# A change to a kernel

A Trainium2 kernel in raw Bass. Each change is traced through the code before it is run; then its result is given, and at the end why.

## The inputs

From the reference program:

~~~python
kernel_name = 'mk_decoder_postln_d1_seqx_r8_d9b96c'
~~~

The reference program's inputs, by name, type and shape:

~~~text
x: float32 [1, 1024, 128]
ctx_1024: float32 [1, 6404, 128]
L0_attn_U: float32 [128, 32]
L0_xattn_Wq: float32 [128, 128]
L0_xattn_bq: float32 [128]
L0_xattn_Wk: float32 [128, 128]
L0_xattn_bk: float32 [128]
L0_xattn_Wv: float32 [128, 128]
L0_xattn_bv: float32 [128]
L0_xattn_Wo: float32 [128, 128]
L0_xattn_bo: float32 [128]
L0_ffn_clip_x: float32 [1]
L0_ffn_clip_down: float32 [1]
L0_ffn_w_gate: float32 [352, 128]
L0_ffn_w_up: float32 [352, 128]
L0_ffn_w_down: float32 [128, 352]
~~~

## The kernel

This version passes the check below. Parts that the changes do not touch are left out, as marked.

~~~python
import math
from contextlib import ExitStack
import concourse.bass as bass
from concourse import mybir
F32 = mybir.dt.float32
BF16 = mybir.dt.bfloat16
I32 = mybir.dt.int32
ALU = mybir.AluOpType
ACT = mybir.ActivationFunctionType
AX = mybir.AxisListType
P = 128
D = 128
R = 32
T = 1024
TQ = T // P
HQ = 512
S = 6404
NT = -(-S // P)
LAST = S - (NT - 1) * P
CT = 3
NC = NT // CT
CK = CT * P
H = 16
DH = D // H
G = 4
NG = H // G
R2 = 2
G2 = G // R2
KR = 59
W2 = P // R2
K_LOAD = 16 * 3 * R2
Q_LOAD = 16 * 4 * R2
Q_FIRST = 16 * 3 * R2
BU = 3
KS = 4
KP = 6
BPC = CT * G // BU
NP = 8
VPC = 4
AHEAD = 5
V_AHEAD = 2 * VPC
DVE_ROWS = 5
PHASES = NG * (T // HQ)
LAST_UNITS = (CT - 1) * G + 1
LAST_BPC = LAST_UNITS // BU
BPP = (NC - 1) * BPC + LAST_BPC
BLOCKS = PHASES * BPP
I = 352
IT = -(-I // P)
ISPANS = [(P, 0, 2), (I - 2 * P, 2, 3)]
EPS = 1e-5
QMAX = 127.0
ROUND = 1.5 * 2.0 ** 23
SCORE_LIMIT = 60.0
X1_DVE = 5
ROUNDED = 1.0 + 2.0 ** -7
SCALE = float(DH) ** -0.5
LOG2E = math.log2(math.e)
QSCALE = SCALE * LOG2E
EW = 512
EH = EW // 2
E_BLOCK = BPC - 2
E_UNITS = NC - 2
EXP2_OFF = 2
EXP2_LEAD = 0x3a8bec00 - EXP2_OFF * 2 ** 23
EXP2 = [9.525652885437012, 28.199888229370117, 45.54460906982422, 132.23011779785156]
E_MIN = -116.0
E_STEPS = 10
E_TAKEN = 4
assert NT == NC * CT and 2 * BPC == NP and NC % KS == 1 and NG % KS == 0 and LAST <= P // G
assert LAST_UNITS % BU == 0 and LAST_BPC == 3 and BLOCKS % NP == 0
def decoder_layer(nc, x, ctx_in, U, Wq, bq, Wk, bk, Wv, bv, Wo, bo, clip_x, clip_down,
                  w_gate, w_up, w_down, out, score_limit=SCORE_LIMIT):
    stack = ExitStack()
    with stack:
        def sb(name, shape, dt=F32):
            return stack.enter_context(nc.sbuf_tensor(name, shape, dt))
        def sem(name):
            return stack.enter_context(nc.semaphore(name))
        k_parts_dram = nc.dram_tensor("k_parts_dram", [NC, 3, P, CK], BF16, kind="Internal")
        q_parts_dram = nc.dram_tensor("q_parts_dram", [2, 3, P, HQ], BF16, kind="Internal")
        shift_dram = nc.dram_tensor("shift_dram", [2, NG, 3, G, HQ], BF16, kind="Internal")
        ps = stack.enter_context(nc.psum_tensor("ps", [P, 8, 512], F32))
        ACC = [6, 7]
        ident = sb("ident", [P, P])
        ident_bf = sb("ident_bf", [P, P], BF16)
        zeros_bf = sb("zeros_bf", [P, 512], BF16)
        ones_row = sb("ones_row", [1, P])
        minus_sel = sb("minus_sel", [P, 1])
        eps_col = sb("eps_col", [P, 1])
        round_col = sb("round_col", [P, 1])
        last_rows = sb("last_rows", [P, G])
        wq_sb = sb("wq_sb", [D, D])
        wk_sb = sb("wk_sb", [D, D])
        wq_turned = sb("wq_turned", [D, D])
        wk_turned = sb("wk_turned", [D, D])
        wv_sb = sb("wv_sb", [D, D])
        wo_sb = sb("wo_sb", [D, D])
        u_sb = sb("u_sb", [D, 4, R])
        bias_cols = sb("bias_cols", [P, 2])
        bv_col = sb("bv_col", [P, 1])
        bv_sq = sb("bv_sq", [P, D])
        bo_bc = sb("bo_bc", [P, D])
        clips = sb("clips", [P, 2])
        sig = sb("sig", [P, 2])
        x_nat = sb("x_nat", [P, TQ, D])
        x_t = sb("x_t", [P, T])
        y_rhs = sb("y_rhs", [P, HQ])
        y_lhs = sb("y_lhs", [P, T])
        neg_n = sb("neg_n", [P, TQ])
        attn_den = sb("attn_den", [P, TQ])
        attn_rden = sb("attn_rden", [P, TQ])
        o_t = sb("o_t", [P, T])
        stats = sb("stats", [P, TQ, 6])
        mean_var = sb("mean_var", [P, TQ, 2])
        rstd = sb("rstd", [P, TQ])
        shift = sb("shift", [P, TQ])
        res = sb("res", [P, TQ, D])
        x1 = sb("x1", [P, TQ, D])
        x1_bo = sb("x1_bo", [P, TQ, D])
        x2 = sb("x2", [P, TQ, D])
        ctx_nat = sb("ctx_nat", [P, 4, CT, D])
        ctx_t = sb("ctx_t", [P, 3, CK])
        bias_rows = sb("bias_rows", [2, D])
        bias_turned = sb("bias_turned", [2, D])
        k_parts = sb("k_parts", [P, KP, 3, CK], BF16)
        q_parts = sb("q_parts", [P, 2, 3, HQ], BF16)
        qr = sb("qr", [P, 2, HQ])
        k_abs = sb("k_abs", [P, NC])
        q_abs = sb("q_abs", [P, 2])
        kq_max = sb("kq_max", [P, 3])
        bound = sb("bound", [1, D])
        flag = sb("flag", [1, 1], I32)
        v_all = sb("v_all", [P, NT, H, DH + 1])
        k_op = sb("k_op", [P, KS, G2, CK], BF16)
        q_op = sb("q_op", [P, 2, G2, HQ], BF16)
        v_op = sb("v_op", [P, 2, CT, G * (DH + 1)])
        probs = sb("probs", [P, NP, BU, 512])
        e_t = sb("e_t", [P, EW])
        e_f = sb("e_f", [P, EW])
        e_u = sb("e_u", [P, EW])
        e_pow = sb("e_pow", [P, EW], I32)
        acc_sb = sb("acc_sb", [P, HQ])
        acc_t = sb("acc_t", [P, HQ // R, R])
        att_rden = sb("att_rden", [P, HQ // R])
# ... lines 146 to 190 left out
        res_ready, var_ready, std_ready, shift_ready = (
            sem("res_ready"), sem("var_ready"), sem("std_ready"), sem("shift_ready"))
        x1_dve, x1_act, x1_turned = sem("x1_dve"), sem("x1_act"), sem("x1_turned")
        x1_t_dve, x1_t_act = sem("x1_t_dve"), sem("x1_t_act")
        q_made, q_hi_ready, q_r_ready, q_mid_ready = (
# ... lines 196 to 222 left out
            def __init__(self, engine, semaphore):
                self.engine, self.semaphore, self.count = engine, semaphore, 0
            def step(self, instruction):
                self.count += 1
                instruction.then_inc(self.semaphore, 1)
                self.engine.wait_ge(self.semaphore, self.count)
# ... lines 229 to 232 left out
        def row_bc(ap):
            v = ap.rearrange("(a n) -> a n", a=1)
            return bass.AP(v.tensor, v.offset, [[0, P], [1, ap.shape[0]]])
        def e_count(ph, c):
            return ph * E_UNITS + max(c - 1, 0) + 1
        def e_low(ap):
            return ap.bitcast(mybir.dt.int16).rearrange("p (t w) -> p t w", w=2)[:, :, 0]
        def turn_bank(n):
            return 4 if n <= TQ or n % 2 == 0 else 0
        def k_bank(n):
            return 5 if n <= TQ or n % 2 == 0 else 1
        def v_bank(n):
            return 6 if n <= TQ or n % 2 == 0 else 7
        def before(n):
            return n - 1 if n <= TQ else n - 2
        def by_dve(n):
            return n < TQ and n % 2 == 1
        def wait_values_copied(engine, n):
            if by_dve(n):
                engine.wait_ge(v_ready_dve, sum(by_dve(i) for i in range(n + 1)))
            else:
                engine.wait_ge(v_ready_act, sum(not by_dve(i) for i in range(n + 1)))
# ... lines 255 to 269 left out
        Q_PARTS = ((0, 3), (24, 3), (48, 1), (56, 3))
        def load_q(sp, slot, half, group_rows, group, signal, counter=None, count=None, only=None,
                   shifts=True):
# ... lines 273 to 333 left out
        def general_shift_pe(pe):
            pe.sem_inc(g_scores_done, 1)
            pe.sem_inc(g_turned, 1)
            with pe.Fori(0, 2 * NG) as n:
                with pe.Fori(0, NC) as c:
# ... lines 339 to 367 left out
            def store_k(n):
                sp.wait_ge(k_parts_ready, n + 1)
                sp.dma_start(k_parts_dram[n].rearrange("a p t -> p a t"), k_parts[:, n % KP]
                             ).then_inc(k_parts_written[n % KP], 16)
            def store_q(half):
                sp.wait_ge(q_parts_ready[half], 1)
                sp.dma_start(q_parts_dram[half].rearrange("a p t -> p a t"), q_parts[:, half]
                             ).then_inc(q_parts_written[half], 16)
# ... lines 376 to 412 left out
            sp.wait_ge(q_parts_written[1], 16)
            def all_written():
                for slot in range(KP):
                    sp.wait_ge(k_parts_written[slot], 16 * len(range(slot, NC, KP)))
            sp.wait_ge(flag_ready, 1)
            with sp.If(sp.value_load(flag[0:1, 0:1]) > 0):
                all_written()
                sp.wait_ge(k_loaded[1], K_LOAD)
                sp.wait_ge(q_first_loaded, Q_FIRST)
                general_shift_sp(sp)
                sp.wait_ge(shift_written, 48 * 2 * NG)
                load_q(sp, 0, 0, slice(0, 32), 0, g_q_loaded, g_turned, 2 * NG + 1)
                load_k(sp, 1, 1, slice(0, 32), g_k_loaded, g_scores_done, 2 * NG * NC * G + 1)
            all_written()
            for ph in range(PHASES):
                half, g = divmod(ph, NG)
                f0 = ph * BPP
                def load(slot, before, chunk, group):
                    load_k(sp, slot, chunk, slice(32 * group, 32 * group + 32), k_loaded[slot],
                           scores_done, before + AHEAD)
                after = (g + 1) % NG
                for c in range(KS, NC):
                    load((ph + c) % KS, f0 + (c - KS + 1) * BPC, c, g)
                    if c - KS < 2 * len(Q_PARTS) and ph < PHASES - 1:
                        load_q(sp, 1 - ph % 2, (ph + 1) // NG, slice(32 * after, 32 * after + 32), after,
                               q_loaded[1 - ph % 2], only=c - KS)
                if ph < PHASES - 1:
                    for k in range(KS):
                        done = BPP if k == KS - 1 else (NC - KS + k + 1) * BPC
                        load((ph + 1 + k) % KS, f0 + done, k, after)
                if ph:
                    half, g = divmod(ph - 1, NG)
                    sp.wait_ge(att_ready, ph)
                    for k in range(G):
                        sp.dma_start(o_t[32 * g + DH * k:32 * g + DH * k + DH, HQ * half:HQ * half + HQ],
                                     att_rows[32 * k:32 * k + DH, :]).then_inc(o_written, 16)
            sp.wait_ge(dve_tail, TAIL_OUT)
            sp.dma_start(out_rows[:, 0:DVE_ROWS, :], res[:, 0:DVE_ROWS, :]).then_inc(out_written, 16)
            sp.wait_ge(out_written, 32)
        @block.gpsimd
        def _(pool):
            chain = Chain(pool, pool_step)
            chain.step(pool.memset(ident[:], 0.0))
            pool.affine_select(out=ident[:], in_=ident[:], compare_op=ALU.not_equal, fill=1.0, base=0,
                               pattern=[[-1, P]], channel_multiplier=1).then_inc(ident_ready, 1)
            pool.memset(eps_col[:], EPS)
            pool.memset(round_col[:], ROUND)
            chain.step(pool.memset(last_rows[:], 1.0))
            pool.wait_ge(w_loaded, W_LOADS)
            for w, turned in ((wk_sb, wk_turned), (bias_rows, bias_turned)):
                for r in range(R2):
                    to = turned[:].rearrange("p (g r d i) -> p g r d i", g=NG, r=R2, i=G2)[:, :, r]
                    of = w[:].rearrange("p (g i r d) -> p g r d i", g=NG, r=R2, i=G2)[:, :, r]
                    pool.tensor_copy(to, of).then_inc(w_turned, 1)
            chain.step(pool.tensor_scalar(wq_sb[:], wq_sb[:], QSCALE, None, ALU.mult))
            for r in range(R2):
                pool.tensor_copy(
                    wq_turned[:].rearrange("p (g r d i) -> p g r d i", g=NG, r=R2, i=G2)[:, :, r],
                    wq_sb[:].rearrange("p (g i r d) -> p g r d i", g=NG, r=R2, i=G2)[:, :, r]
                    ).then_inc(w_turned, 1)
            chain.step(pool.affine_select(out=last_rows[:], in_=last_rows[:], compare_op=ALU.is_ge,
                                          fill=0.0, base=LAST - P // G, pattern=[[-(P // G), G]],
                                          channel_multiplier=1))
            chain.step(pool.affine_select(out=last_rows[:], in_=last_rows[:], compare_op=ALU.is_ge,
                                          fill=0.0, base=P // G - 1, pattern=[[P // G, G]],
                                          channel_multiplier=-1))
            pool.memset(ones_sq[:], 1.0).then_inc(probs_ready, 2)
            pool.memset(v_all[:, :, :, DH:DH + 1], 1.0)
            def lower_parts(n):
                pool.wait_ge(k_r_ready, n + 1)
                pool.tensor_copy(k_parts[:, n % KP, 1, :], kr[:, n % 4, :]).then_inc(k_mid_ready, 1)
                pool.wait_ge(k_mid_ready, n + 1)
                pool.tensor_tensor(k_parts[:, n % KP, 2, :], kr[:, n % 4, :], k_parts[:, n % KP, 1, :],
                                   ALU.subtract).then_inc(k_parts_ready, 1)
            lower_parts(0)
            chain.step(pool.memset(k_op[:], 1.0))
            lower_parts(1)
            pool.tensor_copy(ident_bf[:], ident[:])
            pool.memset(ones_row[:], 1.0)
            pool.memset(q_op[:], 0.0).then_inc(consts_ready, 1)
            for n in range(2, NC - 2):
                lower_parts(n)
            pool.wait_ge(q_r_ready, 2)
            pool.tensor_copy(q_parts[:, 1, 1, :], qr[:, 1, :]).then_inc(q_mid_ready, 1)
            pool.wait_ge(q_mid_ready, 2)
            pool.tensor_tensor(q_parts[:, 1, 2, :], qr[:, 1, :], q_parts[:, 1, 1, :], ALU.subtract
                               ).then_inc(q_parts_ready[1], 1)
            lower_parts(NC - 2)
            lower_parts(NC - 1)
            pool.wait_ge(bo_ready, 1)
            pool.wait_ge(x1_dve, 2)
            pool.wait_ge(x1_act, 1)
            pool.tensor_tensor(
                x1_bo[:], x1[:],
                bass.AP(bo_bc[:].tensor, bo_bc[:].offset, [list(bo_bc[:].ap[0]), [0, TQ], [1, D]]),
                ALU.add).then_inc(x1_bo_ready, 1)
            wait_values_copied(pool, NC - 1)
            wait_values_copied(pool, NC - 2)
            pool.tensor_tensor(v_all[:, NT - 1].rearrange("p (g k) d -> p g k d", k=G),
                               v_all[:, NT - 1].rearrange("p (g k) d -> p g k d", k=G),
                               bass.AP(last_rows[:].tensor, last_rows[:].offset,
                                       [list(last_rows[:].ap[0]), [0, NG], [1, G], [0, DH + 1]]),
                               ALU.mult).then_inc(v_ready, 1)
            def stage(slot, m, tile, head):
                pool.wait_ge(v_ready, 1)
                pool.wait_ge(values_done, m * VPC + VPC)
                pool.tensor_copy(
                    v_op[:, slot].rearrange("p j (h d) -> p j h d", h=G),
                    v_all[:, bass.ds(tile, CT), head:head + G, :]).then_inc(v_staged, 1)
            def powers(ph, c):
                pool.wait_ge(e_step, E_STEPS * (e_count(ph, c) - 1) + 2)
                pool.tensor_scalar(e_pow[:], e_low(e_t[:]), float(2 ** 23), float(EXP2_LEAD),
                                   ALU.mult, ALU.add).then_inc(e_pow_ready, 1)
            for ph in range(PHASES):
                for c in range(NC):
                    m = ph * NC + c
                    stage(m % 2, m, c * CT, ph % NG * G)
                    if c != 1 and c < NC - 1:
                        powers(ph, c)
        @block.scalar
        def _(act):
            chain = Chain(act, act_step)
            act.dma_start(u_sb[:], bass.AP(U.tensor, U.offset, [[R, D], [0, 4], [1, R]])
                          ).then_inc(u_loaded, 16)
            act.dma_start(wk_sb[:], Wk).then_inc(w_loaded, 16)
            act.dma_start(bias_rows[0:1, :], bk.rearrange("(a n) -> a n", a=1)).then_inc(w_loaded, 16)
            act.dma_start(bias_rows[1:2, :], bq.rearrange("(a n) -> a n", a=1)).then_inc(w_loaded, 16)
            act.dma_start(wv_sb[:], Wv).then_inc(w_loaded, 16)
            act.dma_start(wq_sb[:], Wq).then_inc(w_loaded, 16)
            act.preload_act_table(ACT.Exp)
            act.wait_ge(x_turned, 2)
            act.activation(x_t[:, HQ:T], ps[:, 1, :], ACT.Copy).then_inc(x_t_act, 1)
            act.wait_ge(y_made, 1)
            act.activation(y_rhs[R:2 * R, :], ps[R:2 * R, 2, :], ACT.Square)
            act.wait_ge(y_made, 2)
            act.activation(y_rhs[3 * R:P, :], ps[3 * R:P, 3, :], ACT.Square).then_inc(y_ready_act, 1)
            def turn_ctx(n):
                act.wait_ge(ctx_turned, n + 1)
                if n >= 3:
                    act.wait_ge(v_projected, n - 2)
                act.activation(ctx_t[:, n % 3, :], ps[:, turn_bank(n), 0:CK], ACT.Copy
                               ).then_inc(ctx_t_ready, 1)
            def first_part(n):
                act.wait_ge(k_projected, n + 1)
                if n == 0:
                    act.wait_ge(bias_ready, 1)
                if n >= KP:
                    act.wait_ge(k_parts_written[n % KP], 16 * (n // KP))
                    act.wait_ge(k_abs_ready, n - KP + 1)
                act.activation(k_parts[:, n % KP, 0, :], ps[:, k_bank(n), 0:CK], ACT.Identity,
                               bias=bias_cols[:, 0:1]).then_inc(k_hi_ready, 1)
            def copy_values(n):
                act.wait_ge(v_projected, n + 1)
                act.activation(v_all[:, n * CT:n * CT + CT, :, 0:DH],
                               ps[:, v_bank(n), 0:CK].rearrange("p (j h d) -> p j h d", j=CT, d=DH),
                               ACT.Copy).then_inc(v_ready_act, 1)
            turn_ctx(0)
            act.wait_ge(neg_n_ready, 1)
            for j in range(TQ):
                act.wait_ge(dist_done, j + 1)
                act.activation(attn_e[:, j, :], ps[:, 0:2, :], ACT.Exp,
                               bias=neg_n[:, j:j + 1], scale=2.0,
                               accum_out=attn_den[:, j:j + 1]).then_inc(attn_e_ready, 1)
                first_part(j)
                if j % 2 == 0:
                    copy_values(j)
                turn_ctx(j + 1)
            act.preload_act_table(ACT.Sqrt)
            act.wait_ge(attn_o_done, 1)
            act.activation(o_t[:, 0:HQ], ps[:, 2, :], ACT.Copy).then_inc(o_t_act, 1)
            turn_ctx(9)
            first_part(8)
            copy_values(8)
            turn_ctx(10)
            first_part(9)
            copy_values(9)
            turn_ctx(11)
            first_part(10)
            turn_ctx(12)
            copy_values(10)
            act.wait_ge(var_ready, 1)
            act.activation(rstd[:], mean_var[:, :, 1], ACT.Sqrt, bias=eps_col[:]).then_inc(std_ready, 1)
            act.wait_ge(shift_ready, 1)
            for j in range(X1_DVE, TQ):
                last = act.activation(x1[:, j, :], res[:, j, :], ACT.Identity,
                                      scale=rstd[:, j:j + 1], bias=shift[:, j:j + 1])
            last.then_inc(x1_act, 1)
# ... lines 600 to 605 left out
            def first_query_part(half):
                act.wait_ge(q_made, half + 1)
                act.activation(q_parts[:, half, 0, :], ps[:, 2 + half, :], ACT.Identity,
                               bias=bias_cols[:, 1:2]).then_inc(q_hi_ready, 1)
# ... lines 610 to 627 left out
            def exponentials(b, count, columns=BU * 512):
                act.wait_ge(scores_done, count)
                bank = BU * (b % 2)
                act.activation(probs[:, b % NP].rearrange("p u t -> p (u t)")[:, 0:columns],
                               ps[:, bank:bank + BU, :].rearrange("p u t -> p (u t)")[:, 0:columns],
                               ACT.Exp, scale=1.0 / LOG2E).then_inc(probs_ready, 1)
            def shared(s):
                return BU * 512 - EW if s == E_BLOCK else BU * 512
# ... lines 636 to 650 left out
            def norm(signal, target):
                act.wait_ge(dve_tail, signal)
                for j in range(DVE_ROWS, TQ):
                    last = act.activation(target[:, j, :], res[:, j, :], ACT.Identity,
                                          scale=rstd[:, j:j + 1], bias=shift[:, j:j + 1])
                return last
# ... lines 657 to 680 left out
        def spread(dve, js):
            for j in js:
                last = dve.bn_stats(stats[:, j, :], res[:, j, :])
            return last
        def moments(dve):
            for j in range(TQ):
                last = dve.bn_aggr(mean_var[:, j, :], stats[:, j, :])
            return last
        def normalise(dve, target, js):
            for j in js:
                last = dve.tensor_scalar(target[:, j, :], res[:, j, :], mean_var[:, j, 0:1],
                                         rstd[:, j:j + 1], ALU.subtract, ALU.mult)
            return last
        @block.vector
        def _(dve):
# ... lines 696 to 713 left out
            dve.wait_ge(n_made, 1)
            dve.tensor_copy(neg_n[:, 0:4], ps[:, 6, 0:4])
            dve.tensor_copy(neg_n[:, 4:TQ], ps[:, 7, 4:TQ]).then_inc(neg_n_ready, 1)
            dve.tensor_copy(y_lhs[0:R, HQ:T], ps[0:R, 3, :])
            dve.tensor_copy(y_lhs[2 * R:3 * R, HQ:T], ps[2 * R:3 * R, 3, :]).then_inc(y_ready_dve, 1)
            def second_part(n):
                dve.wait_ge(k_hi_ready, n + 1)
                if n >= 4:
                    dve.wait_ge(k_parts_ready, n - 3)
                dve.scalar_tensor_tensor(out=kr[:, n % 4, :], in0=ps[:, k_bank(n), 0:CK],
                                         scalar=bias_cols[:, 0:1], in1=k_parts[:, n % KP, 0, :],
                                         op0=ALU.add, op1=ALU.subtract).then_inc(k_r_ready, 1)
            def absolute(n):
                dve.wait_ge(k_hi_ready, n + 1)
                dve.tensor_reduce(k_abs[:, n:n + 1], k_parts[:, n % KP, 0, :], AX.X, ALU.max,
                                  apply_absolute_value=True).then_inc(k_abs_ready, 1)
            def copy_values(n):
                dve.wait_ge(v_projected, n + 1)
                dve.tensor_copy(v_all[:, n * CT:n * CT + CT, :, 0:DH],
                                ps[:, v_bank(n), 0:CK].rearrange("p (j h d) -> p j h d", j=CT, d=DH)
                                ).then_inc(v_ready_dve, 1)
            each = [(w_gu[0:rows, n, i, :], w_gu_inv[0:rows, n, i:i + 1], w_gu_q[0:rows, n, i, :])
                    for rows, a, b in ISPANS for i in range(a, b) for n in range(2)]
            each.append((w_dn[:], w_dn_s[:, 2:3], w_dn_q[:]))
            def ffn_weights(part):
                if part == 0:
                    dve.wait_ge(ffn_w_loaded, FFN_LOADS)
                    for rows, a, b in ISPANS:
                        dve.tensor_reduce(w_gu_max[0:rows, :, a:b], w_gu[0:rows, :, a:b, :], AX.X, ALU.max,
                                          apply_absolute_value=True)
                    chain.step(dve.tensor_reduce(w_dn_s[:, 0:1], w_dn[:], AX.X, ALU.max,
                                                 apply_absolute_value=True))
                elif part == 1:
                    for rows, a, b in ISPANS:
                        dve.tensor_scalar(w_gu_scale[0:rows, :, a:b], w_gu_max[0:rows, :, a:b], 1.0 / QMAX,
                                          None, ALU.mult)
                    chain.step(dve.tensor_scalar(w_dn_s[:, 1:2], w_dn_s[:, 0:1], 1.0 / QMAX, None, ALU.mult))
                    for rows, a, b in ISPANS:
                        dve.reciprocal(w_gu_inv[0:rows, :, a:b], w_gu_scale[0:rows, :, a:b])
                    chain.step(dve.reciprocal(w_dn_s[:, 2:3], w_dn_s[:, 1:2]))
                elif part == 2:
                    for w, inv, _ in each:
                        last = dve.tensor_scalar(w, w, inv, QMAX, ALU.mult, ALU.min)
                    chain.step(last)
                elif part == 3:
                    for w, _, _ in each:
                        last = dve.tensor_scalar(w, w, -QMAX - 1.0, ROUND, ALU.max, ALU.add)
                    chain.step(last)
                elif part == 4:
                    for w, _, q in each:
                        last = dve.tensor_scalar(q, w, ROUND, None, ALU.subtract)
                    dve.tensor_scalar(dn_diag[:], ident[:], w_dn_s[:, 1:2], None, ALU.mult)
                    chain.step(last)
                elif part == 5:
                    dve.wait_ge(wo_loaded, 16 * 3)
                    dve.wait_ge(probs_ready, 2)
                    dve.tensor_scalar(bv_sq[:], ones_sq[:], bv_col[:], None, ALU.mult
                                      ).then_inc(bv_ready, 1)
                    chain.step(dve.memset(gmax[:], 0.0))
            for j in range(TQ):
                second_part(j)
                if j % 2:
                    copy_values(j)
                absolute(j)
                if j:
                    ffn_weights(j - 1)
            chain.step(dve.reciprocal(attn_rden[:], attn_den[:]))
            dve.wait_ge(attn_o_done, 1)
            dve.tensor_copy(o_t[:, HQ:T], ps[:, 3, :]).then_inc(o_t_dve, 1)
            second_part(8)
            def residual(half):
                dve.wait_ge(o_turned, half + 1)
                for j in range(4 * half, 4 * half + 4):
                    last = dve.scalar_tensor_tensor(out=res[:, j, :],
                                                    in0=ps[:, 2 + half, P * (j % 4):P * (j % 4) + P],
                                                    scalar=attn_rden[:, j:j + 1], in1=x_nat[:, j, :],
                                                    op0=ALU.mult, op1=ALU.add)
                last.then_inc(res_ready, 1)
            residual(0)
            residual(1)
            second_part(9)
            dve.wait_ge(res_ready, 2)
            chain.step(spread(dve, range(TQ)))
            moments(dve).then_inc(var_ready, 1)
            dve.wait_ge(std_ready, 1)
            dve.wait_ge(var_ready, 1)
            chain.step(dve.reciprocal(rstd[:], rstd[:]))
            dve.scalar_tensor_tensor(out=shift[:], in0=mean_var[:, :, 0], scalar=-1.0, in1=rstd[:],
                                     op0=ALU.mult, op1=ALU.mult).then_inc(shift_ready, 1)
            normalise(dve, x1, range(4)).then_inc(x1_dve, 1)
            normalise(dve, x1, range(4, X1_DVE)).then_inc(x1_dve, 1)
            second_part(10)
            absolute(8)
            dve.wait_ge(x1_turned, 2)
            dve.tensor_copy(x_t[:, HQ:T], ps[:, 3, :]).then_inc(x1_t_dve, 1)
            second_part(11)
            absolute(9)
            def second_query_part(half):
                dve.wait_ge(q_hi_ready, half + 1)
                dve.scalar_tensor_tensor(out=qr[:, half, :], in0=ps[:, 2 + half, :],
                                         scalar=bias_cols[:, 1:2], in1=q_parts[:, half, 0, :],
                                         op0=ALU.add, op1=ALU.subtract).then_inc(q_r_ready, 1)
            def absolute_query(half):
                dve.wait_ge(q_hi_ready, half + 1)
                return dve.tensor_reduce(q_abs[:, half:half + 1], q_parts[:, half, 0, :], AX.X, ALU.max,
                                         apply_absolute_value=True)
            second_query_part(0)
            dve.wait_ge(q_r_ready, 1)
            dve.tensor_copy(q_parts[:, 0, 1, :], qr[:, 0, :]).then_inc(q_mid_ready, 1)
            dve.wait_ge(q_mid_ready, 1)
            dve.tensor_tensor(q_parts[:, 0, 2, :], qr[:, 0, :], q_parts[:, 0, 1, :], ALU.subtract
                              ).then_inc(q_parts_ready[0], 1)
            second_part(12)
            absolute(10)
            second_query_part(1)
            second_part(13)
            absolute(11)
            absolute(12)
            absolute_query(0)
            second_part(14)
            absolute(13)
            chain.step(absolute_query(1))
            second_part(15)
            absolute(14)
            absolute(15)
            absolute(16)
            dve.wait_ge(k_abs_ready, NC)
            dve.tensor_reduce(kq_max[:, 0:1], k_abs[:], AX.X, ALU.max)
            chain.step(dve.tensor_reduce(kq_max[:, 1:2], q_abs[:], AX.X, ALU.max))
            dve.tensor_tensor(kq_max[:, 2:3], kq_max[:, 0:1], kq_max[:, 1:2], ALU.mult
                              ).then_inc(kq_ready, 1)
            second_part(16)
            dve.wait_ge(bound_made, 1)
            chain.step(dve.tensor_reduce(bound[:, 0:H],
                                         ps[0:1, 2, 0:D].rearrange("p (x d i) -> p x i d", d=DH, i=G2),
                                         AX.X, ALU.add))
            chain.step(dve.tensor_reduce(bound[:, H:H + 1], bound[:, 0:H], AX.X, ALU.max))
            dve.tensor_scalar(flag[:], bound[:, H:H + 1], score_limit * LOG2E / ROUNDED ** 2, None,
                              ALU.is_gt).then_inc(flag_ready, 1)
            dve.wait_ge(bo_turned, 1)
            dve.tensor_tensor(bo_bc[:], bo_bc[:], ps[:, 3, 0:D], ALU.add).then_inc(bo_ready, 1)
            dve.wait_ge(sig_ready, 1)
            chain.step(dve.tensor_scalar(sig[:], sig[:], 1.0, None, ALU.add))
            chain.step(dve.reciprocal(sig[:], sig[:]))
            chain.step(dve.tensor_scalar(sig[:], sig[:], 1.0 / QMAX, None, ALU.mult))
            dve.wait_ge(flag_ready, 1)
            with dve.If(dve.value_load(flag[0:1, 0:1]) > 0):
                general_shift_dve(dve)
            def add_acc(ph):
                dve.wait_ge(values_done, V_AHEAD + VPC * NC * (ph + 1))
                acc_chain.step(dve.tensor_copy(acc_sb[:], ps[:, ACC[0], :]))
                acc_chain.step(dve.tensor_tensor(acc_sb[:], acc_sb[:], ps[:, ACC[1], :], ALU.add))
            acc_chain = Chain(dve, acc_step)
            halves = (slice(0, EH), slice(EH, EW))
            def take(ph, c):
                block = ph * BPP + c * BPC + E_BLOCK
                bank = BU * (block % 2) + BU - 1
                done = E_STEPS * (e_count(ph, c) - 1)
                dve.wait_ge(scores_done, block + 1 + AHEAD)
                for cols in halves:
                    score = ps[:, bank, 512 - EW + cols.start:512 - EW + cols.stop]
                    dve.tensor_scalar(e_t[:, cols], score, E_MIN, ROUND + EXP2_OFF, ALU.max, ALU.add
                                      ).then_inc(e_step, 1)
                for n, cols in enumerate(halves):
                    score = ps[:, bank, 512 - EW + cols.start:512 - EW + cols.stop]
                    dve.wait_ge(e_step, done + n + 1)
                    dve.scalar_tensor_tensor(out=e_f[:, cols], in0=score, scalar=E_MIN,
                                             in1=e_low(e_t[:, cols]), op0=ALU.max, op1=ALU.subtract
                                             ).then_inc(e_step, 1)
            def power(ph, c):
                block = ph * BPP + c * BPC + E_BLOCK
                done = E_STEPS * (e_count(ph, c) - 1)
                a, b, d, e = EXP2
                for n, cols in enumerate(halves):
                    dve.wait_ge(e_step, done + 2 + n + 1)
                    dve.scalar_tensor_tensor(out=e_u[:, cols], in0=e_f[:, cols], scalar=a,
                                             in1=e_f[:, cols], op0=ALU.add, op1=ALU.mult
                                             ).then_inc(e_step, 1)
                for n, cols in enumerate(halves):
                    dve.wait_ge(e_step, done + 4 + n + 1)
                    dve.scalar_tensor_tensor(out=e_f[:, cols], in0=e_u[:, cols], scalar=d,
# ... lines 895 to 908 left out
            def turn_acc():
                acc_chain.step(dve.transpose(acc_t[:].rearrange("p n d -> p (n d)"), acc_sb[:]))
                acc_chain.step(dve.reciprocal(att_rden[:], acc_t[:, :, DH]))
                acc_chain.step(dve.tensor_tensor(
                    acc_t[:, :, 0:DH], acc_t[:, :, 0:DH],
                    bass.AP(att_rden[:].tensor, att_rden[:].offset,
                            [list(att_rden[:].ap[0]), [1, HQ // R], [0, DH]]), ALU.mult))
# ... lines 916 to 958 left out
            def norm(std, target):
                dve.wait_ge(act_tail, std)
                chain.step(dve.reciprocal(rstd[:], rstd[:]))
                dve.scalar_tensor_tensor(out=shift[:], in0=mean_var[:, :, 0], scalar=-1.0, in1=rstd[:],
                                         op0=ALU.mult, op1=ALU.mult).then_inc(dve_tail, 1)
                normalise(dve, target, range(DVE_ROWS)).then_inc(dve_tail, 1)
            norm(ACT_STD2, x2)
            dve.wait_ge(dve_tail, TAIL_X2)
            dve.wait_ge(act_tail, ACT_X2)
            def global_scale(column, signal):
                dve.wait_ge(pe_tail, signal)
                dve.tensor_reduce(gmax_row[:, column:column + 1], ps[0:1, 2, 0:P], AX.X, ALU.max
                                  ).then_inc(dve_tail, 1)
                dve.wait_ge(pe_tail, signal + 1)
                chain.step(dve.tensor_scalar(act_s[:, 2 * column:2 * column + 1], ps[:, 2, P:P + 1],
                                             sig[:, column:column + 1], None, ALU.mult))
                dve.reciprocal(act_s[:, 2 * column + 1:2 * column + 2],
                               act_s[:, 2 * column:2 * column + 1]).then_inc(dve_tail, 1)
# ... lines 977 to 1029 left out
        def _(pe):
            pe.wait_ge(zeros_ready, 1)
            for _ in range(8):
                pe.matmul(ps[:, 7, :], zeros_bf[:, 0:P], zeros_bf[:], start=True, stop=True)
            pe.wait_ge(ident_ready, 1)
            pe.wait_ge(x_loaded, 16)
            for half in range(2):
                for j in range(4 * half, 4 * half + 4):
                    last = pe.transpose(ps[:, half, P * (j % 4):P * (j % 4) + P], x_nat[:, j, :], ident[:])
                last.then_inc(x_turned, 1)
            def turn(n):
                pe.wait_ge(ctx_loaded[n % 4], 16 * (n // 4 + 1) + (16 if n == NC - 1 else 0))
                if n and n != TQ + 1:
                    pe.wait_ge(ctx_t_ready, before(n) + 1)
                for j in range(CT):
                    last = pe.transpose(ps[:, turn_bank(n), P * j:P * j + P], ctx_nat[:, n % 4, j, :],
                                        ident[:])
                last.then_inc(ctx_turned, 1)
            def project_keys(n):
                pe.wait_ge(ctx_t_ready, n + 1)
                if n and n != TQ + 1:
                    pe.wait_ge(k_r_ready, before(n) + 1)
                pe.matmul(ps[:, k_bank(n), 0:CK], wk_turned[:], ctx_t[:, n % 3, :],
                          start=True, stop=True).then_inc(k_projected, 1)
            def project_values(n):
                if n and n != TQ + 1:
                    wait_values_copied(pe, before(n))
                for j in range(CT):
                    last = pe.matmul(ps[:, v_bank(n), P * j:P * j + P],
                                     ctx_t[:, n % 3, P * j:P * j + P], wv_sb[:], start=True, stop=True)
                last.then_inc(v_projected, 1)
            pe.wait_ge(u_loaded, 16)
            for half, ready in ((0, x_t_dve), (1, x_t_act)):
                pe.wait_ge(ready, 1)
                pe.matmul(ps[:, 2 + half, :], u_sb[:].rearrange("p a r -> p (a r)"),
                          x_t[:, HQ * half:HQ * half + HQ], start=True, stop=True).then_inc(y_made, 1)
            turn(0)
            pe.wait_ge(w_turned, 2 * R2)
            pe.transpose(ps[:, 5, 0:2], bias_turned[:], ident[0:2, 0:2]).then_inc(bias_made, 1)
            pe.wait_ge(y_ready_act, 1)
            pe.wait_ge(y_ready_dve, 1)
            pe.wait_ge(y_consts_ready, 1)
            for j in range(TQ):
                a = 2 * R * (j // 4)
                last = pe.matmul(ps[:, 6 + j // 4, j:j + 1], y_rhs[a:a + 2 * R, P * (j % 4):P * (j % 4) + P],
                                 minus_sel[a:a + 2 * R, :], start=True, stop=True)
            last.then_inc(n_made, 1)
            def distances(j):
                if j == TQ // 2:
                    pe.wait_ge(y_ready_dve, 2)
                if j:
                    pe.wait_ge(attn_e_ready, j)
                for half in range(2):
                    a = 2 * R * half
                    last = pe.matmul(ps[:, half, :], y_lhs[a:a + 2 * R, P * j:P * j + P],
                                     y_rhs[a:a + 2 * R, :], start=True, stop=True)
                last.then_inc(dist_done, 1)
            def attend(j):
                pe.wait_ge(attn_e_ready, j + 1)
                if j == 0:
                    pe.wait_ge(y_ready_dve, 2)
                for b in range(2):
                    last = pe.matmul(ps[:, 2 + b, :], x_nat[:, j, :], attn_e[:, j, HQ * b:HQ * b + HQ],
                                     start=(j == 0), stop=(j == TQ - 1), skip_group_check=True)
                if j == TQ - 1:
                    last.then_inc(attn_o_done, 1)
            for j in range(TQ):
                distances(j)
                if j == 0:
                    pe.wait_ge(bias_ready, 1)
                project_keys(j)
                if j == 0:
                    pe.wait_ge(neg_n_ready, 1)
                project_values(j)
                turn(j + 1)
                attend(j)
            turn(9)
            project_keys(8)
            pe.wait_ge(o_t_act, 1)
            pe.wait_ge(o_t_dve, 1)
            for half in range(2):
                for j in range(4 * half, 4 * half + 4):
                    last = pe.transpose(ps[:, 2 + half, P * (j % 4):P * (j % 4) + P],
                                        o_t[:, P * j:P * j + P], ident[:])
                last.then_inc(o_turned, 1)
            project_values(8)
            for n in range(9, 12):
                turn(n + 1)
                project_keys(n)
                project_values(n)
            turn(13)
            for half in range(2):
                pe.wait_ge(x1_dve, half + 1)
                if half:
                    pe.wait_ge(x1_act, 1)
                for j in range(4 * half, 4 * half + 4):
                    last = pe.transpose(ps[:, 2 + half, P * (j % 4):P * (j % 4) + P], x1[:, j, :], ident[:])
                last.then_inc(x1_turned, 1)
            def project_queries(half, ready):
                pe.wait_ge(ready, 1)
                pe.matmul(ps[:, 2 + half, :], wq_turned[:], x_t[:, HQ * half:HQ * half + HQ],
                          start=True, stop=True).then_inc(q_made, 1)
            project_keys(12)
            pe.wait_ge(w_turned, 3 * R2)
            project_queries(0, x1_t_act)
            turn(14)
            project_queries(1, x1_t_dve)
            project_values(12)
            project_keys(13)
            turn(15)
            project_values(13)
            project_keys(14)
            turn(16)
            project_keys(15)
            project_keys(16)
            project_values(14)
            project_values(15)
            pe.wait_ge(kq_ready, 1)
            pe.transpose(ps[0:1, 2, 0:P], kq_max[:, 2:3], ident[:]).then_inc(bound_made, 1)
            project_values(16)
            pe.wait_ge(bv_ready, 1)
            pe.wait_ge(wo_loaded, 16 * 3)
            pe.wait_ge(q_r_ready, 2)
            pe.matmul(ps[:, 3, 0:D], bv_sq[:], wo_sb[:], start=True, stop=True).then_inc(bo_turned, 1)
            wait_values_copied(pe, NC - 2)
            wait_values_copied(pe, NC - 1)
            pe.wait_ge(consts_ready, 1)
            pe.matmul(ps[:, ACC[0], :], zeros_bf[:, 0:P], zeros_bf[:], start=True, stop=True
                      ).then_inc(values_done, V_AHEAD)
            pe.matmul(ps[:, ACC[1], :], zeros_bf[:, 0:P], zeros_bf[:], start=True, stop=True
                      ).then_inc(scores_done, AHEAD)
            pe.wait_ge(bo_ready, 1)
            pe.wait_ge(flag_ready, 1)
            with pe.If(pe.value_load(flag[0:1, 0:1]) > 0):
                general_shift_pe(pe)
                pe.wait_ge(g_q_loaded, Q_LOAD * (2 * NG + 1))
                pe.wait_ge(g_k_loaded, K_LOAD * (2 * NG * NC + 1))
            pe.wait_ge(k_hi_ready, NC)
            pe.wait_ge(k_r_ready, NC)
            def score(kslot, q, bank, j, k, a):
                i, r = divmod(k, R2)
                return pe.matmul(ps[a:a + P // G, bank, :],
                                 k_op[W2 * r:W2 * r + KR, kslot, i, P * j + a:P * j + a + P // G],
                                 q_op[W2 * r:W2 * r + KR, q, i, :], start=True, stop=True,
                                 skip_group_check=True)
            def scores(kslot, q, ph, last_chunk, s):
                banks = [BU * ((ph * BPP + s) % 2) + u for u in range(BU)]
                packed = last_chunk and s == LAST_BPC - 1
                if packed:
                    for k in range(0, G, R2):
                        score(kslot, q, banks[BU - 1], CT - 1, k, P // G * k)
                for u in range(BU - packed):
                    j, k = divmod(s * BU + u, G)
                    for a in range(0, P, P // G):
                        last = score(kslot, q, banks[u], j, k, a)
                if packed:
                    for k in range(1, G, R2):
                        last = score(kslot, q, banks[BU - 1], CT - 1, k, P // G * k)
                last.then_inc(scores_done, 1)
            def values(slot, first_block, j, last_chunk, count=1, first=False, a=0, b=HQ):
                packed = last_chunk and j == CT - 1
                for k in range(G):
                    block, u = divmod(j * G + (0 if packed else k), BU)
                    for h in range(R2):
                        if packed and h != k // G2:
                            continue
                        last = pe.matmul(ps[32 * k:32 * k + DH + 1, ACC[h], a:b],
                                         v_op[W2 * h:W2 * h + W2, slot, j, (DH + 1) * k:(DH + 1) * (k + 1)],
                                         probs[W2 * h:W2 * h + W2, (first_block + block) % NP, u, a:b],
                                         start=first, stop=True, skip_group_check=True)
                last.then_inc(values_done, count)
            def chunk(ph, c, i=None, reach=0):
                m = ph * NC + c
                q = ph % 2
                f = ph * BPP + c * BPC
                def at(count, step):
                    return count if i is None else pe.to_reg(i * (reach * step) + count)
                def wait(signal, count):
                    if i is not None:
                        pe.wait_ge(consts_ready, 1)
                    pe.wait_ge(signal, count)
                for s in range(LAST_BPC if c == NC - 1 else BPC):
                    if s == 0 and c:
# ... lines 1213 to 1257 left out
            def project_out(half):
                for st in range(4):
                    j = 4 * half + st
                    last = pe.matmul(ps[:, WO_BANKS[half], P * st:P * st + P],
                                     o_t[:, P * j:P * j + P], wo_sb[:], start=True, stop=True)
                last.then_inc(pe_tail, 1)
# ... lines 1264 to 1300 left out
            def spread_max(column, at, first):
                pe.wait_ge(dve_tail, at)
                pe.transpose(ps[0:1, 2, 0:P], gmax[:, column:column + 1], ident[:]).then_inc(pe_tail, 1)
                pe.wait_ge(dve_tail, at + 1)
                pe.matmul(ps[:, 2, P:P + 1], ones_row[:], gmax_row[:, first:first + 1], start=True,
                          stop=True).then_inc(pe_tail, 1)
# ... lines 1307 to 1328 left out
W_LOADS = 16 * 5
FFN_LOADS = 16 * 7
ACC_STEPS = 5
LAST_ACC = ACC_STEPS * (PHASES - 1) + 2
TAIL_WO, TAIL_ACC_T, TAIL_ATT_T = (1, 6), 2, 5
TAIL_DN_BC, TAIL_W_T, TAIL_MAX2, TAIL_GU, TAIL_MAX3, TAIL_DOWN = 3, 4, 7, 9, 15, 17
WO_BANKS = [2, 6]
TAIL_VAR2, TAIL_NORM2, TAIL_X2, TAIL_GM2, TAIL_S2, TAIL_XQ = 4, 7, 8, 9, 11, 12
TAIL_GU_FREE = 12
TAIL_GM3, TAIL_S3, TAIL_HQ, TAIL_VAR3, TAIL_NORM3, TAIL_OUT = 16, 18, 19, 22, 23, 24
ACT_STD2, ACT_X2, ACT_XR, ACT_SILU, ACT_HR, ACT_STD3, ACT_OUT = 2, 3, 4, 5, 8, 10, 11
_INS = ['x', 'ctx_1024', 'L0_attn_U', 'L0_xattn_Wq', 'L0_xattn_bq', 'L0_xattn_Wk', 'L0_xattn_bk',
        'L0_xattn_Wv', 'L0_xattn_bv', 'L0_xattn_Wo', 'L0_xattn_bo', 'L0_ffn_clip_x',
        'L0_ffn_clip_down', 'L0_ffn_w_gate', 'L0_ffn_w_up', 'L0_ffn_w_down']
def kernel(**inputs):
# ... lines 1344 to 1349 left out
    for name in _INS:
        a = _np.ascontiguousarray(inputs[name])
        arrays[f"in_{name}_dram"] = a
        args.append(nc.dram_tensor(f"in_{name}_dram", a.shape, _mybir.dt.from_np(a.dtype),
                                   kind="ExternalInput").ap())
    args.append(nc.dram_tensor("out_0_dram", (1, T, D), F32, kind="ExternalOutput").ap())
# ... lines 1356 to 1359 left out
~~~

## The check

Each version is built for the chip and then run in the instruction-level simulator with its race detector on. The run must end, and the outputs must be finite and agree with the reference within bounds. A version can fail by a data race, a semaphore race, a deadlock, NaN or inf, wrong values, a read of memory that it has not written, or a refusal by the build. The simulator fills memory that was never written with NaN and refuses most reads of bytes that still belong to an earlier tile.

## Change 1, to the kernel above

~~~diff
--- before.py
+++ after.py
@@ -52,7 +52,7 @@
 QMAX = 127.0
 ROUND = 1.5 * 2.0 ** 23
 SCORE_LIMIT = 60.0
-X1_DVE = 5
+X1_DVE = 4
 ROUNDED = 1.0 + 2.0 ** -7
 SCALE = float(DH) ** -0.5
 LOG2E = math.log2(math.e)
@@ -801,7 +801,7 @@
             dve.scalar_tensor_tensor(out=shift[:], in0=mean_var[:, :, 0], scalar=-1.0, in1=rstd[:],
                                      op0=ALU.mult, op1=ALU.mult).then_inc(shift_ready, 1)
             normalise(dve, x1, range(4)).then_inc(x1_dve, 1)
-            normalise(dve, x1, range(4, X1_DVE)).then_inc(x1_dve, 1)
+            dve.sem_inc(x1_dve, 1)
             second_part(10)
             absolute(8)
             dve.wait_ge(x1_turned, 2)
~~~

### Trace

1. The diff, in order.
- Hunk 1: `X1_DVE` goes from 5 to 4. It bounds the scalar loop `for j in range(X1_DVE, TQ)`, so it touches `x1` row 4, `res` row 4, `rstd` column 4, `shift` column 4 and the `x1_act` increment.
- Hunk 2: `normalise(dve, x1, range(4, X1_DVE)).then_inc(x1_dve, 1)` becomes `dve.sem_inc(x1_dve, 1)`. The semaphore is `x1_dve`, and no memory operand remains.

2. Coverage of `x1`. Before, the vector engine wrote rows 0..3 and 4, and the scalar engine wrote 5, 6, 7. After, the vector engine writes 0..3 through `range(4)`, and the scalar loop is `range(4, 8)`, giving rows 4, 5, 6, 7. All 8 rows are written once. Keeping the old call would have given `range(4, 4)` with `last` unbound, but the hunk removes that call.

3. Does the scalar engine have its operands for row 4? It computes `res[:, 4, :]` times `rstd[:, 4:5]` plus `shift[:, 4:5]` after `act.wait_ge(shift_ready, 1)`. The increment sits on the vector instruction that makes the whole `shift`. The reciprocal that makes `rstd` is a `chain.step`, awaited before that instruction issues. `res` was awaited by `dve.wait_ge(res_ready, 2)` still earlier. The instruction is an Identity with per-partition scale and bias in SBUF, the form already used for row 5. (res - mean) * rstd equals res * rstd + (-mean * rstd), so the value agrees apart from rounding.

4. Who reads row 4? The PE runs `pe.wait_ge(x1_dve, half + 1)` and, for half 1, `pe.wait_ge(x1_act, 1)`, then transposes j = 4..7. `last.then_inc(x1_act, 1)` sits on row 7, and the Trainium skill describes the scalar queue as strict FIFO, so row 4 precedes row 7. The Pool addition waits for `x1_dve` 2 and `x1_act` 1. Row 4 is covered in both printed readers.

5. Counts. `x1_dve` still reaches 2, so neither `wait_ge(x1_dve, 2)` starves. The scalar engine's row 4 needs only `shift_ready`, whose increment stands before both `x1_dve` increments in the vector program. No wait cycle is added.

6. What does each value of `x1_dve` now mean? The vector stream is:
- `normalise(dve, x1, range(4)).then_inc(x1_dve, 1)`: four `tensor_scalar` instructions, with the increment on completion of row 3.
- `dve.sem_inc(x1_dve, 1)`: no engine work and no wait before it.
- `second_part(10)`, starting with `dve.wait_ge(k_hi_ready, 11)`.
Can the bare increment land before row 3 completes? The Trainium skill's PSUM page separates engine instructions from sequencer-only ones, semaphore ops among the latter. The sequencer waits only for prior instructions to be dispatched, so a trailing increment is no completion signal. Nothing like `dve.wait_ge(x1_dve, 1)` stands between the two. The bare increment can therefore be first, giving 1 while row 3, and perhaps earlier rows, is still in the pipe.

7. Follow the waiter. For half 0 the PE executes `pe.wait_ge(x1_dve, 1)` with no `x1_act` wait, then transposes `x1[:, 0, :]` through `x1[:, 3, :]`. Value 1 can be met by the attached increment (rows written) or by the bare one (rows not certainly written). Earlier both increments were engine-attached on one in-order queue, so the first was always row 3's. Now two unordered increments can meet one wait, and the transposes of half 0 may overlap the writes of rows 0..3.

8. Does another wait cover half 0? The PE's preceding work is `turn(13)`, which depends on `ctx_loaded` and `ctx_t_ready`; neither follows row 3. If the PE arrives late the data may be good, but the ordering is still missing. The threshold 2 needs both increments and is sound: half 1 and the Pool engine see rows 0..3 complete.

9. Other neighbours. `second_part(10)` reads PSUM bank `k_bank(10)` = 5 and writes `kr`, untouched by the change. The later `x_t` copy waits `x1_turned` 2, unchanged.

10. Weighing. Coverage, operands, counts and thresholds of 2 hold. The one fault is `wait_ge(x1_dve, 1)`, which either of two unordered increments may satisfy. The data hazard on `x1` rows 0..3 is its consequence, and the ambiguous wait exists on every schedule. The forecast is a semaphore race, with some chance of passing if the simulator holds a bare increment behind the vector queue.

Verdict before the run: it fails with a semaphore race (chance of passing: 27 in 100).

### Result

The version failed with a semaphore race.

~~~text
SemaphoreRace: PE (I-6646) waits for semaphore $138 x1_dve >= 1, which can be met by DVE (I-2985) (incremented it to 1) and also by DVE (I-2986) (incremented it to 2): on hardware the wait may pass after either.
~~~

## Trying a fix

Steps 6 and 7 found this: I-2985 is row 3's attached increment, I-2986 the bare `dve.sem_inc(x1_dve, 1)`, and either can meet the PE's wait for 1. The bare increment must follow the attached one, so `dve.wait_ge(x1_dve, 1)` belongs between them.

~~~diff
--- before.py
+++ after.py
@@ -802,4 +802,5 @@
                                      op0=ALU.mult, op1=ALU.mult).then_inc(shift_ready, 1)
             normalise(dve, x1, range(4)).then_inc(x1_dve, 1)
+            dve.wait_ge(x1_dve, 1)
             dve.sem_inc(x1_dve, 1)
             second_part(10)
~~~

The new wait lets the bare increment issue only after row 3's has landed. The PE's wait for 1 then counts only the attached increment, and the other is ordered after it. The total stays 2, so the waits for 2 are still met, and the new wait depends only on earlier vector work, so no cycle arises. A left-out reader of row 4 without an `x1_act` wait is the remaining, small risk. Chance of passing: 94 in 100.

The patched version passed the check.

The run confirms that the added wait removes the reported race and that all waits on the executed paths, printed and left out, are still met; the patched version was not run on a chip. The patch cures the fault and keeps the whole change. It gives up letting the vector queue pass on to `second_part(10)` before row 3 completes. Another place to mend is the attached increment: `then_inc(x1_dve, 2)` on row 3, with the bare one deleted, which was not run.

## Why change 1 failed

The deciding rule is in the Trainium skill's PSUM page: semaphore ops are sequencer instructions, for which the sequencer waits only until earlier instructions are dispatched, so such an increment is no completion signal. An increment that a wait did not count is safe when it is ordered after the wait or after the increments that the wait counted; here it was ordered after neither.

In the original kernel the second increment was attached to row 4's `tensor_scalar`, behind row 3 on a strict FIFO engine. With the failing version, by the same rule, a chip could transpose rows 0 to 3 before they are fully written; that was not run on a chip.

The trace in hindsight. The forecast was right. Step 6 decided it, by separating the bare increment from the one attached to row 3, and step 7 matched both to the half-0 wait. The result settles step 10's doubt whether the simulator would hold a bare increment behind the vector queue: it accepts no such order. The overlap on `x1` in step 7 is a consequence of the same fault, not a second one, and the patched version lacks it.

To carry over. When an increment attached to an engine instruction is replaced by a bare `sem_inc` to keep a count, check every wait at a lower threshold: unless something orders it after the earlier attached one or after that wait, the bare increment may arrive first and meet that wait.
